# A change to a kernel

A Trainium2 kernel in raw Bass. Each change is traced through the code before it is run; then its result is given, and at the end why.

## The inputs

The reference program's inputs, by name, type and shape:

~~~text
x: float32 [6250, 256]
src: int32 [100000]
dst: int32 [100000]
edge_weight: float32 [100000]
L0_gnn_W0: float32 [256, 256]
L0_gnn_b0: float32 [256]
L0_gnn_g0: float32 [256]
L0_gnn_beta0: float32 [256]
L0_gnn_W1: float32 [256, 256]
L0_gnn_b1: float32 [256]
L0_gnn_g1: float32 [256]
L0_gnn_beta1: float32 [256]
L0_ffn_Wr: float32 [256, 8]
L0_ffn_br: float32 [8]
L0_ffn_ln_g: float32 [8, 256]
L0_ffn_ln_b: float32 [8, 256]
L0_ffn_W1: float32 [8, 256, 1024]
L0_ffn_b1: float32 [8, 1024]
L0_ffn_W2: float32 [8, 1024, 256]
L0_ffn_b2: float32 [8, 256]
L1_gnn_W_self: float32 [256, 256]
L1_gnn_b_self: float32 [256]
L1_gnn_W_msg: float32 [256, 256]
L1_gnn_b_msg: float32 [256]
L1_gnn_ln_gamma: float32 [256]
L1_gnn_ln_beta: float32 [256]
L1_ffn_attention_mask: float32 [8, 1, 1, 512]
L1_ffn_wr: float32 [256, 1]
L1_ffn_br: float32 [1]
L1_ffn_w1: float32 [256, 1024]
L1_ffn_b1: float32 [1024]
L1_ffn_w2: float32 [1024, 256]
L1_ffn_b2: float32 [256]
~~~

## The kernel

This version passes the check below. Parts that the changes do not touch are left out, as marked.

~~~python
from contextlib import ExitStack
import numpy as np
import concourse.bass as bass
from concourse import mybir
ALU = mybir.AluOpType
ACT = mybir.ActivationFunctionType
AX = mybir.AxisListType.X
F32 = mybir.dt.float32
BF16 = mybir.dt.bfloat16
F16 = mybir.dt.float16
U16 = mybir.dt.uint16
I32 = mybir.dt.int32
P = 128
# ... lines 14 to 24 left out
PAIR = 2
# ... lines 26 to 29 left out
HALF, QUARTERS = 4, 4
CH = EC
PLAN = HALF * QUARTERS
SPLIT = 8
GC = CH // SPLIT
LAYERS = SPLIT // 2
SEGS = SPLIT * NT
BIG = CH // PAIR
PIECES = -(-(BIG + SEGS) // PLAN) * PLAN
COLUMNS = PAIR * PIECES
AHEAD = 2 * HALF * PAIR
REACH = GC // PAIR + NT
MID = EC // 2
# ... lines 43 to 58 left out
BATCH = 7
BATCHES = GC // BATCH
assert CH % SU == 0 and EU == 2 * PAIR and HALF * PAIR < EU * LAG and LAG < GROUPS and GC % PAIR == 0 and CH * P >= E and CH < 1 << 10 and 2 * PIECES < 1 << 13
assert SPLIT * GC == CH and MID % GC == 0 and GC <= P and BATCHES * BATCH == GC and BATCHES % 2 == 0 and LAST < P
# ... lines 63 to 65 left out
class Chain:
    def __init__(self, eng, sem):
        self.eng, self.sem, self.n, self.base = eng, sem, 0, 0
    def done(self, ins):
        ins.then_inc(self.sem, 1)
        self.n += 1
    def settle(self, but=0):
        self.eng.wait_ge(self.sem, self.base + self.n - but)
    def link(self, ins):
        self.done(ins)
# ... lines 76 to 81 left out
def gate(eng, sem, value, passed):
    eng.wait_ge(sem, value)
# ... lines 84 to 88 left out
class Program:
    def __init__(self, nc, ctx):
        self.nc, self.ctx, self.names, self.stage = nc, ctx, 0, ""
    def sb(self, name, shape, dt=F32, ctx=None):
        return (ctx or self.ctx).enter_context(self.nc.sbuf_tensor(self.stage + name, shape, dt))
    def ps(self, name, shape, ctx):
        return ctx.enter_context(self.nc.psum_tensor(self.stage + name, shape, F32))
    def sem(self, name, ctx):
        return self.nc.alloc_semaphore(self.stage + name)
def sort_edges_and_normalize(p, io, dram):
    nc = p.nc
    with ExitStack() as ctx:
# ... lines 101 to 106 left out
        ones_row = p.plan[:, 0:GC // 2].bitcast(F16)
# ... lines 108 to 111 left out
        before = p.sb("before16", [P, P], F16, ctx)
        before_twice = p.plan[0:NT, GC:GC + TWICE].bitcast(F32)
# ... lines 114 to 129 left out
        hot = lambda ap: ap.rearrange("p (c m) -> p c m", c=BATCH)
        in_ranks = ranks[:].rearrange("p k c -> p (k c)")
        in_mask = mask[:].rearrange("p u c -> p (u c)").bitcast(F32)
        lane_hot = [hot(in_ranks[:, slot * BATCH * P:(slot + 1) * BATCH * P]) for slot in range(SLOTS - 1)]
        lane_hot.append(hot(in_mask[:, 0:BATCH * P]))
        col_hot, values = ([hot(take(BATCH * GC)) for slot in range(SLOTS)] for k in range(2))
        edge_lane, edge_col = [take(EC), p.rec1[:, 0, :]], [take(EC), p.rec1[:, 1, :]]
        edge_rec = [p.edge_row[:].bitcast(F32), p.edge_weight[:, EC:2 * EC]]
        placed = [p.ps(f"placed{k}", [P, 2, 512], ctx) for k in range(2)]
        counted = p.ps("counted", [P, 2, 512], ctx)
        small = p.ps("small", [P, 512], ctx)
        psw = [p.ps("psw", [P, 512], ctx), counted[:, 1, :]]
        s = lambda name: p.sem(name, ctx)
# ... lines 143 to 155 left out
        group_out = [placed[0][:, h, 0:GC] for h in range(2)]
        PER = 2 * BATCHES
        def columns_at(i, h, b):
            return bass.ds(2 * GC * i + GC * h + BATCH * b, BATCH)
        def wide(ap, width):
            return ap.unsqueeze(2).to_broadcast([P, BATCH, width])
        AHEAD = 2
        @block.gpsimd
        def _(pool):
# ... lines 165 to 168 left out
            c.done(nc.gpsimd.iota(p.iota[:], [[1, P]], base=0, channel_multiplier=0,
# ... lines 170 to 177 left out
            nc.gpsimd.iota(p.chunk_no[:], [[1, PIECES]], base=0, channel_multiplier=0,
                           allow_small_or_imprecise_dtypes=True).then_inc(s_const, 1)
            nc.gpsimd.iota(p.part_no[:], [[0, 1]], base=0, channel_multiplier=1,
                           allow_small_or_imprecise_dtypes=True).then_inc(s_const, 1)
            nc.gpsimd.iota(p.node_no[:], [[P, NT]], base=0, channel_multiplier=1,
                           allow_small_or_imprecise_dtypes=True).then_inc(s_const, 1)
        @block.scalar
        def _(act):
# ... lines 186 to 194 left out
            def whole(i, h):
                act.wait_ge(s_placed, SLOTS + PER * i + BATCHES * (h + 1))
                nc.scalar.activation(p.edge_local[:, bass.ds(2 * GC * i + GC * h, GC)], group_out[h],
                                     ACT.Copy).then_inc(s_whole, 1)
            def weigh(i, h, b):
# ... lines 200 to 202 left out
                for j in range(BATCH):
                    at = bass.ds(2 * GC * i + GC * h + BATCH * b + j, 1)
# ... lines 205 to 213 left out
        def _(sp):
            def load(out, source, sem):
                for a, b in ((0, EVEN), (EVEN, EROWS)):
                    sp.dma_start(out[a:b, :], source[a * EC:b * EC].rearrange("(p c) -> p c", c=EC)).then_inc(sem, 16)
                sp.dma_start(out[EROWS:EROWS + 1, 0:ETAIL],
                             source[EROWS * EC:E].rearrange("(a c) -> a c", a=1)).then_inc(sem, 16)
# ... lines 220 to 248 left out
        def _(pe):
            def place():
                with pe.Fori(0, LAYERS) as i:
                    for h in range(2):
                        pe.wait_ge(s_whole, 2 * i + h + 1)
                        for b in range(BATCHES):
# ... lines 255 to 257 left out
                            for j in range(BATCH):
                                mm = nc.tensor.matmul(group_out[h], lane_hot[slot][:, j, :], values[slot][:, j, :],
                                                      start=(b == 0 and j == 0),
                                                      stop=(b == BATCHES - 1 and j == BATCH - 1))
                            mm.then_inc(s_placed, 1)
            def count(k):
                for t in range(NT):
                    pe.wait_ge(s_mask, NT * k + t + 1)
                    for half in range(2):
                        mm = nc.tensor.matmul(counted[0:TWICE, half, 0:MID], strip[:, NT - 1 - t:NT - 1 - t + TWICE],
                                              mask[:, t % U, half * MID:(half + 1) * MID],
# ... lines 269 to 273 left out
            def rank(k):
                pe.wait_ge(s_base, k + 1)
                for t in range(NT):
# ... lines 277 to 280 left out
                    for half in range(2):
                        cols, out = slice(half * MID, (half + 1) * MID), slots[turns[t % U]][:, half, :]
                        nc.tensor.matmul(out, before[:], mask[:, t % U, cols], start=True, stop=False)
                        mm = nc.tensor.matmul(out, chosen[:, t:t + 1].to_broadcast([TWICE, P]), base[0:TWICE, cols],
# ... lines 285 to 305 left out
        def _(dve):
            c = Chain(dve, s_dve)
            M = TWICE
            def count(k):
                with dve.Fori(0, STEPS) as i:
                    for u in range(U):
                        t = U * i + u
                        dve.wait_ge(s_counted, NT * k + t + 1)
                        nc.vector.tensor_scalar(mask[:, u, :], win[:], p.iota[:, bass.ds(t, 1)], None,
                                                ALU.is_equal).then_inc(s_mask, 1)
                dve.wait_ge(s_counted, U + NT * (k + 1))
                by_group = lambda ap: ap[0:M, :].rearrange("p (g c) -> p g c", g=SPLIT)
                for g in range(SPLIT):
                    half, at = divmod(g * GC, MID)
                    c.done(nc.vector.tensor_tensor_scan(running[0:M, g * GC:(g + 1) * GC], ones_row[0:M, :],
                                                        counted[0:M, half, at:at + GC], 0.0, ALU.mult, ALU.add))
                c.settle()
                nc.vector.tensor_copy(full[0:M, :], by_group(running)[:, :, GC - 1]).then_inc(s_full, 1)
# ... lines 324 to 329 left out
                for h, rows_of in enumerate((slice(0, 64), slice(64, M))):
                    bounds = p.bounds[rows_of, k, :, :]
                    of = lambda ap: ap[rows_of, 0:SPLIT].rearrange("p (b h) -> p b h", h=2)[:, :, h]
                    c.link(nc.vector.tensor_scalar(bounds[:, :, 0], p.chunk_no[rows_of, 0:LAYERS], float(2 * GC * P),
                                                   float(h * GC * P), ALU.mult, ALU.add))
# ... lines 335 to 337 left out
                c.link(nc.vector.tensor_tensor(by_group(base_i), by_group(running),
                                               start[0:M, :].unsqueeze(2).to_broadcast([M, SPLIT, GC]), ALU.add))
# ... lines 340 to 344 left out
            def rank(k):
                def make(t, u):
                    nc.vector.tensor_scalar(mask[:, u, :], win[:], p.iota[:, bass.ds(t, 1)], None,
                                            ALU.is_equal).then_inc(s_again, 1)
# ... lines 349 to 376 left out
            def place():
                with dve.Fori(0, LAYERS) as i:
                    for h in range(2):
                        for b in range(BATCHES):
                            slot, n, at = (BATCHES * h + b) % SLOTS, PER * i + BATCHES * h + b, columns_at(i, h, b)
                            dve.wait_ge(s_placed, n + 1)
                            nc.vector.tensor_tensor(col_hot[slot], p.chunk_no[:, 0:GC].unsqueeze(1).to_broadcast([P, BATCH, GC]),
                                                    wide(edge_col[0][:, at], GC), ALU.is_equal).then_inc(s_col, 1)
                            nc.vector.tensor_tensor(lane_hot[slot], p.iota[:].unsqueeze(1).to_broadcast([P, BATCH, P]),
                                                    wide(edge_lane[0][:, at], P), ALU.is_equal).then_inc(s_lane, 1)
# ... lines 387 to 423 left out
            with dve.Fori(0, STEPS) as i:
                for u in range(U):
                    norm.take(flat(xb[:, bass.ds(U * i + u, 1), :]), U * i + u).then_inc(s_dve, 1)
# ... lines 427 to 431 left out
class RowNorm:
    def __init__(self, p, ctx, room=None):
        self.p = p
        tag = f"n{p.names}"
        p.names += 1
        sizes = {"stats": [P, NT, 6], "mean": [P, NT], "half": [P, NT], "var": [P, NT], "rstd": [P, NT], "shift": [P, NT]}
        self.stats, self.mean, self.half, self.var, self.rstd, self.shift = room.rooms if room else (
            p.sb(tag + name, size, F32, ctx) for name, size in sizes.items())
        self.rooms = (self.stats, self.mean, self.half, self.var, self.rstd, self.shift)
        self.s_var = p.sem(tag + "s_var", ctx)
        self.s_std = p.sem(tag + "s_std", ctx)
        self.s_shift, self.s_by_dve, self.s_by_act = (p.sem(tag + x, ctx) for x in ("s_shift", "s_by_dve", "s_by_act"))
    def take(self, row, t):
        return self.p.nc.vector.bn_stats(self.stats[:, bass.ds(t, 1), :].rearrange("p a s -> p (a s)"), row)
    def finish(self, dve, c, part=0, t=slice(0, NT), shift=False):
        v, st = self.p.nc.vector, self.stats[:, t, :]
        mean, half, var, rstd = (x[:, t] for x in (self.mean, self.half, self.var, self.rstd))
        c.done(v.tensor_tensor(mean, st[:, :, 1], st[:, :, 4], ALU.add))
        c.done(v.tensor_tensor(half, st[:, :, 1], st[:, :, 4], ALU.subtract))
# ... lines 451 to 453 left out
        c.done(v.tensor_tensor(half, half, half, ALU.mult))
        c.done(v.tensor_scalar(var, var, 4.0 / D, None, ALU.mult))
        c.settle()
        c.link(v.tensor_tensor(var, var, half, ALU.add))
# ... lines 458 to 469 left out
    def apply(self, dve, buf, out):
# ... lines 471 to 473 left out
        with dve.Fori(0, STEPS) as i:
            for u in range(self.BY_DVE):
                t = bass.ds(U * i + u, 1)
                v.tensor_scalar(flat(out[:, t, :]), flat(buf[:, t, 0:D]), self.mean[:, t], self.rstd[:, t],
                                ALU.subtract, ALU.mult).then_inc(self.s_by_dve, 1)
    def apply_rest(self, act, buf, out):
        act.wait_ge(self.s_shift, 1)
        with act.Fori(0, STEPS) as i:
            for u in range(self.BY_DVE, U):
                t = bass.ds(U * i + u, 1)
# ... lines 484 to 492 left out
def send_steps(sp, made, dram, buf, sem):
    with sp.Fori(0, STEPS) as i:
        for counted, per in made:
            sp.wait_ge(counted, per * i + per)
        sp.dma_start(dram[bass.ds(P * U * i, P * U), :].rearrange("(t p) d -> p t d", p=P),
                     buf[:, bass.ds(U * i, U), 0:D]).then_inc(sem, 16)
class Binning:
    def __init__(self, p, ctx, bins, chunks):
        self.p, self.bins, self.chunks = p, bins, chunks
        tag = f"b{p.names}"
        p.names += 1
        self.count = p.sb(tag + "count", [P, bins], F32, ctx)
        self.start = p.sb(tag + "start", [P, bins], F32, ctx)
        self.total = p.sb(tag + "total", [P, 2 * bins + 2], F32, ctx)
        self.total_i = p.sb(tag + "total_i", [P, bins + 1], I32, ctx)
        self.full = p.sb(tag + "full", [P, bins + 1], F32, ctx)
        self.cum = p.sb(tag + "cum", [P, bins], F32, ctx)
        self.onesb = p.sb(tag + "onesb", [P, bins], F32, ctx)
        self.ended = p.sb(tag + "ended", [P, chunks], F32, ctx)
        self.ps = p.ps(tag + "ps", [P, 512], ctx)
        self.psrow = p.ps(tag + "psrow", [P, 1024], ctx)
        self.s_count = p.sem(tag + "s_count", ctx)
        self.s_sums = p.sem(tag + "s_sums", ctx)
        self.s_whole = p.sem(tag + "s_whole", ctx)
        self.s_cum = p.sem(tag + "s_cum", ctx)
        self.s_ended = p.sem(tag + "s_ended", ctx)
        self.s_row = p.sem(tag + "s_row", ctx)
    def products(self, pe, k, count, s_count):
        p, nc, B = self.p, self.p.nc, self.bins
        pe.wait_ge(s_count, k + 1)
        nc.tensor.matmul(self.ps[:, 0:B], p.before[:], self.count[:], start=True, stop=True)
        nc.tensor.matmul(self.ps[:, 64:64 + B], p.ones[:], self.count[:], start=True, stop=True)
        nc.tensor.matmul(self.ps[0:B, 128:129], self.count[:], p.ones[:, 0:1], start=True, stop=True).then_inc(self.s_sums, 1)
        pe.wait_ge(self.s_whole, k + 1)
        nc.tensor.matmul(self.ps[0:B, 192:193], p.upto[0:B, 0:B], self.full[0:B, B:B + 1],
# ... lines 528 to 534 left out
    def starts(self, dve, c, k, shift, chunk):
# ... lines 536 to 540 left out
        c.done(nc.vector.tensor_copy(self.start[:], self.ps[:, 0:B]))
        c.done(nc.vector.tensor_scalar(self.total[:, 0:B], self.ps[:, 64:64 + B], float(chunk - 1), None, ALU.add))
        c.done(nc.vector.tensor_scalar(self.total[0:B, B:B + 1], self.ps[0:B, 128:129], float(chunk - 1), None, ALU.add))
# ... lines 544 to 551 left out
        c.link(nc.vector.tensor_scalar(self.cum[:], self.cum[:], float(chunk), -1.0, ALU.mult, ALU.add))
        c.link(nc.vector.tensor_tensor(self.start[:], self.start[:], self.cum[:], ALU.add))
    def table(self, dve, c, k, row):
        p, nc, B, M = self.p, self.p.nc, self.bins, self.chunks
        dve.wait_ge(self.s_cum, k + 1)
        c.link(nc.vector.tensor_copy(self.total[0:B, B + 1:B + 2], self.ps[0:B, 192:193]))
        nc.vector.tensor_scalar(self.ended[0:B, :], p.chunk_no[0:B, 0:M], self.total[0:B, B + 1:B + 2], None,
                                ALU.is_ge).then_inc(self.s_ended, 1)
        dve.wait_ge(self.s_row, k + 1)
        c.link(nc.vector.tensor_scalar(row[0:1, 0:M], self.psrow[0:1, 0:M], float(B - 1), None, ALU.min))
def at_least_one(eng, value, most):
    register = eng.alloc_register()
    eng.reg_alu(register, value, 1, ALU.max)
    return eng.snap(register, min_val=1, max_val=most)
HOSTED = LAYERS * 2 * BATCHES
HOT_SLOTS = 3
BEHIND = 2
def place_turns():
    col = [m * 23 // 14 for m in range(HOSTED)]
# ... lines 571 to 578 stand in the diff
        parts = [room[:, a:z] for a, z in zip(starts, starts[1:])]
        self.tiles_used = -(-starts[-1] // D)
        assert self.tiles_used <= NT - 1
        hot = lambda ap: ap.rearrange("p (c m) -> p c m", c=BATCH)
        self.lane_hot = [hot(ap) for ap in parts[0:HOT_SLOTS]]
        self.col_hot = [hot(ap) for ap in parts[HOT_SLOTS:HOT_SLOTS + 2]]
        self.values = [ap.rearrange("p (c f m) -> p c f m", c=BATCH, f=2) for ap in parts[HOT_SLOTS + 2:]]
        self.out = [p.ps(f"hosted{k}", [P, 512], ctx)[:, 0:2 * GC] for k in range(2)]
        self.lane, self.col = p.rec1[:, 0, :], p.rec1[:, 1, :]
        self.fields = [p.edge_weight[:, EC:2 * EC], p.edge_weight[:, 0:EC]]
        self.s_lane, self.s_col, self.s_scaled, self.s_placed, self.s_whole, self.s_back = (
            p.sem("h_" + x, ctx) for x in ("s_lane", "s_col", "s_scaled", "s_placed", "s_whole", "s_back"))
    def make_columns(self, dve, m):
# ... lines 592 to 604 stand in the diff
        if b == 0 and group >= 2:
            pe.wait_ge(self.s_whole, group - 1)
        pe.wait_ge(self.s_lane, m + 1)
        pe.wait_ge(self.s_scaled, m + 1)
        for j in range(BATCH):
            mm = self.p.nc.tensor.matmul(self.out[group % 2], self.lane_hot[m % HOT_SLOTS][:, j, :],
                                         self.values[m % HOT_SLOTS][:, j, :, :].rearrange("p f m -> p (f m)"),
                                         start=(b == 0 and j == 0), stop=(b == BATCHES - 1 and j == BATCH - 1))
        mm.then_inc(self.s_placed, 1)
    def act(self, act, h1):
        p, nc = self.p, self.p.nc
        def weigh(m):
            act.wait_ge(self.s_col, m + 1)
            if m >= HOT_SLOTS:
                act.wait_ge(self.s_placed, m - HOT_SLOTS + 1)
            for j in range(BATCH):
                for f, field in enumerate(self.fields):
                    last = nc.scalar.activation(self.values[m % HOT_SLOTS][:, j, f, :], self.col_hot[m % 2][:, j, :], ACT.Copy,
                                                scale=field[:, BATCH * m + j:BATCH * m + j + 1])
            last.then_inc(self.s_scaled, 1)
        def whole(group):
            act.wait_ge(self.s_placed, BATCHES * (group + 1))
            nc.scalar.activation(p.rec1[:, :, GC * group:GC * (group + 1)],
                                 self.out[group % 2].rearrange("p (f c) -> p f c", f=2), ACT.Copy).then_inc(self.s_whole, 1)
        LATE = 1
        for m in range(HOSTED):
            weigh(m)
            if m >= BATCHES and m % BATCHES == LATE:
                whole(m // BATCHES - 1)
        whole(SPLIT - 1)
        act.wait_ge(self.s_placed, HOSTED)
        act.dma_start(p.xb[:, 0:self.tiles_used, :], tiles(h1, 0, self.tiles_used)).then_inc(self.s_back, 16)
        act.wait_ge(self.s_back, 16)
def sum_over_edges(p, source, order, weighted, fresh, own=None, centre=(), hosts=False):
    nc, v = p.nc, p.nc.vector
    with ExitStack() as ctx:
        counts_too = fresh and not weighted
        cols = D + 1 if counts_too else D
        fields = 2 if weighted else 1
        got = p.sb("got", [P, SU, cols], F32, ctx)
        got_pairs = got[:].rearrange("p (w r) d -> p w r d", r=PAIR)
        onehot = p.sb("onehot", [P, AHEAD, P], F32, ctx)
        spare = p.sb("spare", [P, 4], F32, ctx)
        now = p.sb("now", [P, 2, 2, HALF * PAIR], F32, ctx) if weighted else None
        if not counts_too:
            banks = [p.ps(f"sums{i}", [P, 512], ctx) for i in range(4)]
            sums = [[banks[2 * half + j // 2][:, j % 2 * D:(j % 2 + 1) * D] for j in range(HALF)]
                    for half in range(2)]
# ... lines 653 to 659 stand in the diff
        s_ready, s_built, s_onehot, s_sum = s("s_ready"), s("s_built"), s("s_onehot"), s("s_sum")
        s_landed, s_free = s("s_landed"), s("s_free")
        if centre:
            middle = p.sb("middle", [P, len(centre)], F32, ctx)
            s_totals, s_middle, s_centred = s("s_totals"), s("s_middle"), s("s_centred")
        if own is not None:
            own_rhs, own_biases = own
            own_row, own_flip, own_bias = p.moe_b2[:, 0:2, :], p.moe_b2[:, 2:4, :], p.moe_b2[0:1, 4, :]
            ps_flip = [p.ps(f"own_ps_flip{q}", [P, 512], ctx) for q in range(2)]
            ps_own = [p.ps(f"own_ps{q}", [P, 512], ctx) for q in range(2)]
            banks = banks + ps_flip + ps_own
            s_put, s_flip, s_copied, s_own, s_taken, s_kept = (
                s("own_" + x) for x in ("s_put", "s_flip", "s_copied", "s_own", "s_taken", "s_kept"))
        plan = p.plan[0:1, 0:PIECES // PLAN * (PLAN + QUARTERS)].rearrange("a (g v) -> a g v", v=PLAN + QUARTERS)
        freed = p.plan[0:1, PIECES // PLAN * (PLAN + QUARTERS):]
        if fresh:
            room = p.acc[:].rearrange("p t d -> p (t d)")
            at = 0
            M = TWICE
# ... lines 679 to 682 left out
            dense = [take(CH), p.rec1[:, 1, :]][0:fields]
# ... lines 684 to 687 left out
            dense_flip = [take(SPLIT * P, GC) for k in range(fields)]
            chunk, above, below = (take(PIECES) for k in range(3))
            pick, inside = [take(PIECES, GC) for r in range(PAIR)], [take(PIECES) for r in range(PAIR)]
# ... lines 691 to 701 left out
            cell, cell_i = p.sb("cell", [P, 6 * LAYERS + 1 + 2 * PAIR], F32, ctx), p.sb("cell_i", [P, 2 * LAYERS], I32, ctx)
            minus, halved = ([cell[:, 6 * LAYERS + 1 + PAIR * n + r:6 * LAYERS + 2 + PAIR * n + r] for r in range(PAIR)]
# ... lines 704 to 710 left out
            def wide(n):
                return [banks[2 * n + h][:, 0:z - a] for h, (a, z) in enumerate(parts)]
            def by_column(table):
                return table[:, 0:COLUMNS].rearrange("p (n r) -> p n r", r=PAIR)
            count_row = banks[7][0:1, 0:CH // EU]
# ... lines 716 to 718 left out
        def over_steps(eng, step):
            if hosted:
                for i in range(STEPE):
                    step(i, None)
            elif own is None:
# ... lines 724 to 731 left out
        def _(sp):
            if fresh:
                sp.wait_ge(s_plan, 3)
            def step(i):
                _, used = nc.values_load_multi_w_load_instructions(
                    freed[:, bass.ds(GROUPS * i, GROUPS)], (mybir.EngineType.SP,), min_val=0, max_val=PIECES // HALF,
                    skip_runtime_bounds_check_because="the table counts groups of four pieces, from one up")
                for h in range(GROUPS):
                    if not (isinstance(i, int) and h < LAG):
                        sp.wait_ge(s_sum, at_least_one(sp, used[h], PIECES // HALF))
# ... lines 742 to 747 left out
        def _(act):
            if fresh:
                for k in range(fields):
                    act.wait_ge(s_turned, k + 1)
                    for n in range(2):
                        nc.scalar.activation(dense_flip[k][:, 512 * n:512 * (n + 1)], banks[2 * k + n][0:GC, :],
                                             ACT.Copy).then_inc(s_kept_flip, 1)
                def clear(a, b):
                    nc.scalar.activation(room[:, a:b], p.eps[:].to_broadcast([P, b - a]), ACT.Copy,
# ... lines 757 to 773 left out
            def step(t, q):
                rows_of = flat(p.xb[:, bass.ds(t, 1), :])
# ... lines 776 to 783 left out
            if hosted:
                hosted.act(act, source)
        @block.gpsimd
        def _(pool):
            if counts_too:
# ... lines 789 to 791 left out
            for g in range(CH // EU):
                if g >= GROUPS:
                    pool.wait_ge(s_free, g - GROUPS + 1)
                for c in range(EU * g, EU * (g + 1)):
                    pool.indirect_dma_start(got[:, c % SU, 0:D], None, source,
                                            bass.IndirectOffsetOnAxis(ap=p.edge_row[:, c:c + 1], axis=0)
                                            ).then_inc(s_got[g % GROUPS], 16)
        @block.tensor
        def _(pe):
            if fresh:
                def turn(k):
                    for g in range(SPLIT):
                        last = nc.tensor.transpose(banks[2 * k + g // 4][0:GC, g % 4 * P:(g % 4 + 1) * P],
                                                   dense[k][:, g * GC:(g + 1) * GC], p.ident[:])
                    last.then_inc(s_turned, 1)
                pe.wait_ge(s_dense, 1)
                for k in range(fields):
                    turn(k)
                pe.wait_ge(s_layer, 1)
                pe.wait_ge(s_kept_flip, 2 * fields)
                for bank in banks[0:6]:
# ... lines 813 to 827 left out
                pe.wait_ge(s_pick, PAIR * SPLIT)
                for g, (first, end) in enumerate(reach):
                    for k in range(fields):
                        for r in range(PAIR):
                            for out, (a, z) in zip(wide(PAIR * k + r), parts):
# ... lines 833 to 840 left out
            def step(i, q):
                turn = flat(plan[:, bass.ds(i, 1), :])
                _, where = nc.values_load_multi_w_load_instructions(
                    turn[:, 0:PLAN], (mybir.EngineType.PE,), min_val=0, max_val=SU // PAIR - 1,
                    skip_runtime_bounds_check_because="the plan holds remainders by SU // PAIR")
# ... lines 846 to 848 left out
                for k in range(QUARTERS):
                    pe.wait_ge(s_landed, at_least_one(pe, need[k], CH // EU))
                    pe.wait_ge(s_onehot, QUARTERS * i + k + 1)
                    pe.wait_ge(s_added[HALF - 1], QUARTERS * i + k + 1)
                    for j in range(HALF):
                        pair = got_pairs[:, bass.ds(where[k * HALF + j], 1), :, :].rearrange("p a r d -> p (a r) d")
                        for r in range(PAIR):
                            mm = nc.tensor.matmul(sums[k % 2][j], onehot[:, ((k % 2) * HALF + j) * PAIR + r, :],
                                                  pair[:, r, :], start=(r == 0), stop=(r == PAIR - 1))
                    mm.then_inc(s_sum, 1)
                    if hosted:
                        for m, turn_of in enumerate(place_turns()[2]):
                            if turn_of == QUARTERS * i + k:
                                hosted.place(pe, m)
# ... lines 863 to 877 left out
        def _(dve):
            def unpack(c):
                whole = p.rec1[:, 0, :] if weighted else p.edge_local[:, 0:CH]
# ... lines 881 to 885 left out
            def segments(c):
# ... lines 887 to 890 left out
                number = p.chunk_no[0:M, :]
# ... lines 892 to 896 left out
                for r in range(PAIR):
                    c.done(v.tensor_scalar(minus[r], p.part_no[:], -1.0, -float(P * r), ALU.mult, ALU.add))
                    c.done(v.tensor_scalar(halved[r], p.part_no[:], -float(r), 1.0 / PAIR, ALU.add, ALU.mult))
# ... lines 900 to 904 left out
                c.done(v.scalar_tensor_tensor(out=at_start, in0=number[:, 0:L], scalar=float(2 * NT), in1=whole[:, :, 0],
                                              op0=ALU.mult, op1=ALU.add))
                c.done(v.scalar_tensor_tensor(out=at_end, in0=number[:, 0:L], scalar=float(2 * NT), in1=whole[:, :, 1],
                                              op0=ALU.mult, op1=ALU.add))
                for b in range(L):
                    c.done(v.tensor_scalar(groups[b], number[:, 0:CH // EU], float(EU // PAIR), float(EU // PAIR - 1), ALU.mult, ALU.add))
# ... lines 911 to 917 left out
                for b in range(L):
                    if b >= 2:
                        dve.wait_ge(s_low, b - 1)
                    v.tensor_scalar(ended[b % 2], number, at_end[:, b:b + 1], None, ALU.is_ge).then_inc(s_ended, 1)
                    if b >= 2:
                        dve.wait_ge(s_high, b - 1)
                    v.tensor_scalar(started[b % 2], number, at_start[:, b:b + 1], None, ALU.is_ge).then_inc(s_started, 1)
            def tiles_of_pieces(c):
                tile = p.tile_of[0][0:1, 0:PIECES]
                dve.wait_ge(s_tiles, LAYERS)
                for source, (a, b) in zip(wide(0), parts):
                    c.done(v.tensor_tensor(chunk[:, a:b], p.chunk_no[:, a:b], source, ALU.subtract))
                    c.done(v.tensor_scalar(tile[:, a:b], source[0:1, :], float(SEGS - 1), None, ALU.min))
                c.done(v.memset(freed[:, 0:LAG], 1))
                c.done(v.tensor_scalar(freed[:, LAG:], p.chunk_no[0:1, 0:CH // EU - LAG], float(EU // PAIR),
                                       float(EU // PAIR - 1), ALU.mult, ALU.add))
# ... lines 934 to 937 left out
                for out, n in ((above, 1), (below, 2)):
                    for source, (a, b) in zip(wide(n), parts):
                        c.done(v.scalar_tensor_tensor(out=out[:, a:b], in0=chunk[:, a:b], scalar=float(PAIR * P), in1=source,
                                                      op0=ALU.mult, op1=ALU.subtract))
                c.settle()
                for g, (first, end) in enumerate(reach):
                    for r in range(PAIR):
                        v.tensor_scalar(pick[r][:, first:end], chunk[0:GC, first:end], -float(GC // PAIR * g),
                                        halved[r][0:GC, :], ALU.add, ALU.is_equal).then_inc(s_pick, 1)
# ... lines 947 to 949 left out
                dve.wait_ge(s_pick, PAIR * SPLIT)
# ... lines 951 to 954 left out
            def plans(c):
                numbers = chunk[0:1, :]
                c.done(v.tensor_single_scalar(freed[:, LAG:], freed[:, LAG:], 2, ALU.arith_shift_right))
                c.link(v.tensor_scalar(row_i, numbers, float((1 << 16) * PAIR // SU + 1), None, ALU.mult))
                v.tensor_scalar(freed[:, LAG:], freed[:, LAG:], 1.0, None, ALU.add).then_inc(s_plan, 1)
                c.link(v.tensor_single_scalar(row_i, row_i, 16, ALU.arith_shift_right))
                v.scalar_tensor_tensor(out=plan[:, :, 0:PLAN], in0=row_i.rearrange("a (g v) -> a g v", v=PLAN),
                                       scalar=-float(SU // PAIR), in1=numbers.rearrange("a (g v) -> a g v", v=PLAN),
                                       op0=ALU.mult, op1=ALU.add).then_inc(s_plan, 1)
                dve.wait_ge(s_plan, 2)
                last = numbers.rearrange("a (g q j) -> a g q j", q=QUARTERS, j=HALF)[:, :, :, HALF - 1]
                quarter = row_i[:, 0:PIECES // HALF].rearrange("a (g q) -> a g q", q=QUARTERS)
# ... lines 967 to 969 left out
                for r in range(PAIR):
                    c.done(v.tensor_scalar(inside[r], above, minus[r], None, ALU.is_ge))
                c.settle()
                for r in range(PAIR):
# ... lines 974 to 977 left out
                for r in range(PAIR):
                    for n, (a, b) in enumerate(parts):
                        c.done(v.scalar_tensor_tensor(out=by_column(p.edge_local)[:, a:b, r], in0=wide(r)[n], scalar=1.0,
                                                      in1=inside[r][:, a:b], op0=ALU.add, op1=ALU.mult))
                        if weighted:
                            c.done(v.tensor_copy(by_column(p.edge_weight)[:, a:b, r], wide(PAIR + r)[n]))
                c.done(v.memset(p.edge_local[:, COLUMNS:], 0.0))
                if weighted:
                    c.done(v.memset(p.edge_weight[:, COLUMNS:], 0.0))
                c.settle()
                v.tensor_scalar(p.edge_local[:], p.edge_local[:], 1.0, None, ALU.subtract).then_inc(s_placed, 1)
                dve.wait_ge(s_placed, 1)
            TURN = HALF * PAIR
            def build(half, c, built):
                out = onehot[:, half * TURN:(half + 1) * TURN, :]
                if weighted:
                    v.tensor_copy(now[:, half, 0, :], p.edge_local[:, bass.ds(c, TURN)]).then_inc(s_built, 1)
                    v.tensor_copy(now[:, half, 1, :], p.edge_weight[:, bass.ds(c, TURN)]).then_inc(s_built, 1)
                    dve.wait_ge(s_built, 2 * built)
                    for j in range(TURN):
# ... lines 998 to 1004 stand in the diff
            if weighted:
                v.tensor_tensor(own_bias, own_biases[0][0:1, :], own_biases[1][0:1, :], ALU.add).then_inc(s_ready, 1)
            elif counts_too:
                v.memset(got[:, :, D:D + 1], 1.0).then_inc(s_ready, 1)
            if fresh:
                c = Chain(dve, s_dve)
                unpack(c)
# ... lines 1012 to 1017 stand in the diff
            if not fresh:
                v.memset(p.acc[:], 0.0).then_inc(s_added[HALF - 1], 1)
            else:
                v.memset(spare[:, 2:4], 0.0).then_inc(s_added[HALF - 1], 1)
                dve.wait_ge(s_zeroed, 4)
            def step(g):
                _, tile_regs = nc.values_load_multi_w_load_instructions(
                    p.tile_of[0][0:1, bass.ds(PLAN * g, PLAN)], (mybir.EngineType.DVE,),
                    min_val=0, max_val=NT - 1,
                    skip_runtime_bounds_check_because="the table counts the tiles that ended, and is cut at NT - 1")
                for k in range(QUARTERS):
                    turn = QUARTERS * g + k + 1
                    if not hosted:
                        turn = dve.snap(turn)
                    dve.wait_ge(s_sum, turn)
                    for j in range(HALF):
                        if j == 0:
                            dve.wait_ge(s_added[HALF - 1], turn + 1)
                        else:
                            dve.wait_ge(s_added[j - 1], turn)
                        a = p.acc[:, bass.ds(tile_regs[k * HALF + j], 1), 0:cols].rearrange("p a d -> p (a d)")
                        v.tensor_tensor(a, a, sums[k % 2][j], ALU.add).then_inc(s_added[j], 1)
                    build(k % 2, PAIR * PLAN * g + (k + 2) * TURN, turn + 2)
                    if hosted:
                        for n, make in enumerate((hosted.make_columns, hosted.make_lanes)):
# ... lines 1043 to 1045 left out
            if hosted:
# ... lines 1047 to 1052 left out
class Project:
    def __init__(self, p, ctx, rhs, cols, put, take, then):
        self.p, self.rhs, self.cols, self.put, self.take, self.then = p, rhs, cols, put, take, then
        n = len(rhs)
        self.slots = p.sb("pr_rows", [P, U, n, D], F32, ctx)
        self.flip = p.sb("pr_flip", [P, U, n * D], F32, ctx)
        self.spare = p.sb("pr_spare", [P, 6], F32, ctx)
        self.ps_flip = [p.ps(f"pr_psflip{i}", [P, 512], ctx) for i in range(4)]
        self.ps_out = [p.ps(f"pr_psout{i}", [P, 512], ctx) for i in range(4)]
        self.s_put, self.s_flip, self.s_copied, self.s_out, self.s_taken = (
            p.sem(f"pr_{x}", ctx) for x in ("s_put", "s_flip", "s_copied", "s_out", "s_taken"))
# ... lines 1064 to 1072 left out
    def dve(self, dve, c):
        p, n = self.p, len(self.rhs)
        follows = self.then is not None
        def put(t, u):
            for ins in self.put(t, [self.slots[:, u, k, :] for k in range(n)]):
                ins.then_inc(self.s_put, 1)
# ... lines 1079 to 1136 left out
def gnn_dense(p, wk, mean_of_edges, row_bias, gamma, beta, func, residual, copy, left=None, shift=True, counted=False):
    nc, v = p.nc, p.nc.vector
    with ExitStack() as ctx:
# ... lines 1140 to 1148 left out
        ps_flip = [p.ps(f"g_psflip{i}", [P, 512], ctx) for i in range(BANKS)]
        ps_out = [p.ps(f"g_psout{i}", [P, 512], ctx) for i in range(BANKS)]
        s = lambda name: p.sem("g_" + name, ctx)
# ... lines 1152 to 1188 left out
        def _(act):
# ... lines 1190 to 1219 left out
            if residual is not None:
# ... lines 1221 to 1223 left out
                elif shift:
# ... lines 1225 to 1284 left out
def route_to_experts(p):
    nc, v = p.nc, p.nc.vector
    with ExitStack() as outer:
        logits = p.sb("r_logits", [P, NT, EX], F32, outer)
        with ExitStack() as ctx:
# ... lines 1290 to 1293 left out
            ps_flip = [p.ps(f"r_psflip{i}", [P, 512], ctx) for i in range(4)]
            ps_out = [p.ps(f"r_psout{i}", [P, 512], ctx) for i in range(4)]
            s_dve, s_columns, s_flip, s_copied, s_out, s_taken, s_total, s_base = (
                p.sem("r_" + x, ctx) for x in ("s_dve", "s_columns", "s_flip", "s_copied", "s_out", "s_taken",
# ... lines 1298 to 1336 left out
            def _(dve):
# ... lines 1338 to 1341 left out
                wide = lambda ap: ap.unsqueeze(2).to_broadcast([P, NT, EX])
                across = lambda ap: ap.unsqueeze(1).to_broadcast([P, NT, EX])
# ... lines 1344 to 1361 left out
        with ExitStack() as ctx:
# ... lines 1363 to 1370 left out
            s_dve, s_gap, s_exp = (p.sem("r2_" + n, ctx) for n in ("s_dve", "s_gap", "s_exp"))
            block = ctx.enter_context(nc.Block())
            def wide(ap):
                return ap.unsqueeze(2).to_broadcast([P, NT, EX])
# ... lines 1375 to 1382 left out
            def _(dve):
                c = Chain(dve, s_dve)
                c.link(v.tensor_scalar(expert[:, 0, :], p.iota[:, 0:EX], -float(EX), None, ALU.add))
                c.link(v.tensor_copy(expert[:, 1:NT, :], expert[:, 0:1, :].to_broadcast([P, NT - 1, EX])))
# ... lines 1387 to 1394 left out
                for k, hot in enumerate((hot0, hot1)):
                    c.link(v.tensor_reduce(top[k][:], values[:], AX, ALU.max))
                    c.link(v.tensor_tensor(tmp[:], values[:], wide(top[k][:]), ALU.is_equal))
                    c.link(v.tensor_tensor(tmp[:], tmp[:], expert[:], ALU.mult))
                    c.link(v.tensor_reduce(first[:], tmp[:], AX, ALU.min))
                    c.link(v.tensor_tensor(hot[:], expert[:], wide(first[:]), ALU.is_equal))
# ... lines 1401 to 1429 left out
def dispatch(p, into, places, choices):
    nc = p.nc
    with ExitStack() as ctx:
        s_sent = p.sem("d_s_sent", ctx)
# ... lines 1434 to 1442 left out
        def _(pool):
            limit = last_index(pool, places - 1)
            for t in range(NT):
# ... lines 1446 to 1450 left out
                for k in range(choices):
                    pool.indirect_dma_start(into[0:places, :], bass.IndirectOffsetOnAxis(ap=p.place_i[:, k, t:t + 1], axis=0),
# ... lines 1453 to 1455 left out
def combine(p, source, choices, share, norm, sent, normed):
    nc, v = p.nc, p.nc.vector
    with ExitStack() as ctx:
        got = p.sb("c_got", [P, U, TOP, D], F32, ctx)
        s = lambda name: p.sem("c_" + name, ctx)
# ... lines 1461 to 1491 left out
        def _(pool):
            for t in range(NT):
                if t >= U:
                    pool.wait_ge(s_used, t - U + 1)
                for k in range(choices):
                    pool.indirect_dma_start(got[:, t % U, k, :], None, source,
                                            bass.IndirectOffsetOnAxis(ap=p.place_i[:, k, t:t + 1], axis=0)
# ... lines 1499 to 1504 left out
def ffn(p, source, result, count, weights, experts, func):
    nc, v = p.nc, p.nc.vector
    W1, W2, b1, b2 = weights
    with ExitStack() as ctx:
# ... lines 1509 to 1521 left out
        ps_x = [p.ps(f"f_ps_x{i}", [P, KB, FT], ctx) for i in range(2)]
        ps_h = [p.ps(f"f_ps_h{i}", [P, 2, FT], ctx) for i in range(HB // 2)]
        ps_y = [p.ps(f"f_ps_y{i}", [P, 2, D], ctx) for i in range(2)]
        s = lambda name: p.sem("f_" + name, ctx)
# ... lines 1526 to 1541 left out
        def expert(eng, t):
            return eng.value_load(p.tile_plan[0:1, bass.ds(t, 1), 0], min_val=0, max_val=EX - 1)
        @block.sync
        def _(sp):
            x_dram = source.rearrange("(t p c) d -> t p c d", p=P, c=2)
            y_dram = result[0:count * FT, :].rearrange("(t p c) d -> t p c d", p=P, c=2)
            def at(ap, t):
                return ap[bass.ds(t, 1)].rearrange("a p c d -> (a p) c d")
            def load_x(t, k):
                sp.dma_start(xin[:, k, :, :], at(x_dram, t)).then_inc(s_x[k], 16)
            def plan(t, n):
                _, values = nc.values_load_multi_w_load_instructions(
                    p.tile_plan[0:1, bass.ds(t, n), :].rearrange("a n v -> a (n v)"), (mybir.EngineType.SP,),
                    min_val=0, max_val=EX - 1,
                    skip_runtime_bounds_check_because="the plan holds expert numbers below EX and zeros and ones")
                return [values[2 * j:2 * j + 2] for j in range(n)]
            def load_w1(k, e, new):
                sp.dma_start(w1[:, k, :, :], W1[bass.ds(e, 1)].rearrange("a (b p) h -> (a p) b h", p=P),
                             cond=new).then_inc(s_w1[k], 16)
            def load_w2(k, e, new):
                sp.dma_start(w2[:, k, :, :], W2[bass.ds(e, 1)].rearrange("a (b p) d -> (a p) b d", p=P),
# ... lines 1563 to 1653 left out
        def _(act):
            def tile(t, k, uses, left):
                if experts:
                    e = expert(act, t)
                for j in range(HB):
                    bias = flat(b1[:, bass.ds(e, 1), j:j + 1]) if experts else b1[:, j:j + 1]
# ... lines 1660 to 1664 left out
        def _(dve):
            def evacuate(t, k, uses):
# ... lines 1667 to 1669 left out
                for kb in range(KB):
                    if experts:
                        ins = v.tensor_scalar(xT[:, k, kb, :], ps_x[k][:, kb, :], p.ln_g[:, kb, bass.ds(e, 1)],
                                              p.ln_b[:, kb, bass.ds(e, 1)], ALU.mult, ALU.add)
                    else:
                        ins = v.tensor_copy(xT[:, k, kb, :], ps_x[k][:, kb, :])
                    ins.then_inc(s_xT, 1)
# ... lines 1677 to 1679 left out
            def tile(t, k, uses, left):
# ... lines 1681 to 1687 left out
                for blk in range(2):
                    bias = flat(b2[:, bass.ds(e, 1), :]) if experts else b2[:]
                    v.tensor_tensor(y[:, k, blk, :], ps_y[k][:, blk, :], bias, ALU.add).then_inc(s_y, 1)
            over_tiles(dve, tile)
def modulate_half(p, pair, out, wr, weights):
    nc, v = p.nc, p.nc.vector
    with ExitStack() as outer:
# ... lines 1695 to 1698 left out
        s_weights, s_base, s_kept = (p.sem("h_" + n, outer) for n in ("s_weights", "s_base", "s_kept"))
        with ExitStack() as ctx:
            junk = p.sb("h_junk", [P, D], F32, ctx)
            s_dots = p.sem("h_s_dots", ctx)
# ... lines 1703 to 1739 left out
        with ExitStack() as ctx:
# ... lines 1741 to 1745 left out
            many = p.edge_local[:, 0:WAYS * NT].rearrange("p (w t) -> p w t", w=WAYS)
            nums, enough, steps_up = (p.sb("h_" + n, [P, WAYS], F32, ctx)
                                              for n in ("nums", "enough", "steps_up"))
            ps_n = p.ps("h_ps_n", [P, 512], ctx)
            s_dve, s_n, s_sum, s_hot, s_found = (p.sem("h2_" + n, ctx) for n in ("s_dve", "s_n", "s_sum", "s_hot", "s_found"))
# ... lines 1751 to 1758 left out
            ps_found = p.ps("h_ps_found", [P, 512], ctx)
# ... lines 1760 to 1786 left out
            def _(dve):
# ... lines 1788 to 1801 left out
                c.done(v.tensor_scalar(pad[:], p.iota[:, 0:MOD_COLS], float(P), p.part_no[:, 0:1], ALU.mult, ALU.add))
# ... lines 1803 to 1807 left out
                c.done(v.tensor_copy(five[:, :, 1], p.part_no[:, 0:1].to_broadcast([P, NT])))
# ... lines 1809 to 1813 left out
                def search(r, values, first):
                    c.link(v.memset(at, first))
                    for n in range(ROUNDS):
                        step = float((WAYS + 1) ** (ROUNDS - 1 - n))
                        c.link(v.tensor_scalar(steps_up[:], p.iota[:, 1:WAYS + 1], step, at, ALU.mult, ALU.add))
                        c.link(v.tensor_tensor(many, values.unsqueeze(1).to_broadcast([P, WAYS, NT]),
                                               steps_up[:].unsqueeze(2).to_broadcast([P, WAYS, NT]), ALU.is_ge))
# ... lines 1821 to 1831 left out
                c.done(v.tensor_scalar(tie[:], high[:], at, None, ALU.is_equal))
# ... lines 1833 to 1840 left out
                v.tensor_scalar(tie[:], low[:], at, None, ALU.is_equal).then_inc(s_n, 1)
# ... lines 1842 to 1865 left out
                for i in range(STEPS):
                    t = slice(U * i, U * i + U)
                    c.done(v.tensor_tensor(column_hot[:, t, :], p.iota[:, 0:MOD_COLS].unsqueeze(1).to_broadcast([P, U, MOD_COLS]),
                                           high[:, t].unsqueeze(2).to_broadcast([P, U, MOD_COLS]), ALU.is_equal))
                    c.done(v.tensor_tensor(lane_hot[:, t, :], p.iota[:].unsqueeze(1).to_broadcast([P, U, P]),
                                           low[:, t].unsqueeze(2).to_broadcast([P, U, P]), ALU.is_equal))
                    c.settle()
                    v.tensor_tensor(carried[i], column_hot[:, t, :].unsqueeze(2).to_broadcast([P, U, 5, MOD_COLS]),
                                    five[:, t, :].unsqueeze(3).to_broadcast([P, U, 5, MOD_COLS]), ALU.mult).then_inc(s_hot, 1)
# ... lines 1875 to 1885 left out
        with ExitStack() as ctx:
# ... lines 1887 to 1893 left out
            ps_x = [p.ps(f"f_ps_x{i}", [P, KB, FT], ctx) for i in range(2)]
            ps_h = [p.ps(f"f_ps_h{i}", [P, 2, FT], ctx) for i in range(HB // 2)]
            ps_y = [p.ps(f"f_ps_y{i}", [P, 2, D], ctx) for i in range(2)]
            s = lambda name: p.sem("f_" + name, ctx)
# ... lines 1898 to 1903 left out
            def _(pool):
                limit = last_index(pool, N - 1)
                for t in range(MOD_TILES):
                    for blk in range(2):
                        pool.indirect_dma_start(held(t)[:, blk, :, :].rearrange("p k d -> p (k d)"), None, pair,
                                                bass.IndirectOffsetOnAxis(ap=token[:, 2 * t + blk:2 * t + blk + 1], axis=0)
# ... lines 1910 to 2005 left out
        p.ident, p.before, p.upto, p.ones, p.iota = (p.sb(n, [P, P]) for n in ("ident", "before", "upto", "ones", "iota"))
        p.chunk_no, p.part_no, p.node_no = p.sb("chunk_no", [P, PIECES]), p.sb("part_no", [P, 1]), p.sb("node_no", [P, NT])
# ... lines 2008 to 2010 left out
        p.edge_local, p.edge_weight = (p.sb(n, [P, COLUMNS + AHEAD]) for n in ("edge_local", "edge_weight"))
# ... lines 2012 to 2073 left out
~~~

## The check

Each version is built for the chip and then run in the instruction-level simulator with its race detector on. The run must end, and the outputs must be finite and agree with the reference within bounds. A version can fail by a data race, a semaphore race, a deadlock, NaN or inf, wrong values, a read of memory that it has not written, or a refusal by the build. The simulator fills memory that was never written with NaN and refuses most reads of bytes that still belong to an earlier tile. The race detector takes semaphore waits and drains, with what follows from them, as order. Queue order serves between TensorE's matmuls and transposes, except in the row-tile case below; on another engine it does not order a compute instruction's write after an earlier compute instruction's read, whatever the distance. It also counts as data races, when nothing orders them, two engines on one PSUM bank and 32-partition quadrant, reads included; two matmuls from different row tiles of one tiling mode into one bank and quadrant; and two Pool instructions in which different Q7 cores both read or both write the same 16 partitions, the cores being counted from each operand's start partition. A wait on an engine's compute instruction covers its earlier compute instructions. Most reads of SBUF or PSUM bytes last written under another tensor's name are refused, padding included.

## Change 1, to the kernel above

~~~diff
--- before.py
+++ after.py
@@ -571,8 +571,8 @@
     lane = [(46 * m + 23) // 28 for m in range(HOSTED)]
     return col, lane, [max(a, b) + BEHIND for a, b in zip(col, lane)]
 class HostedPlacing:
-    def __init__(self, p, ctx):
-        self.p = p
+    def __init__(self, p, ctx, numbers):
+        self.p, self.numbers = p, numbers
         room = p.xb[:].rearrange("p t d -> p (t d)")
         widths = HOT_SLOTS * [BATCH * P] + 2 * [BATCH * GC] + HOT_SLOTS * [2 * BATCH * GC]
         starts = [sum(widths[:n]) for n in range(len(widths) + 1)]
@@ -592,13 +592,13 @@
         if m >= 2:
             dve.wait_ge(self.s_scaled, m - 1)
         at = self.col[:, BATCH * m:BATCH * (m + 1)].unsqueeze(2).to_broadcast([P, BATCH, GC])
-        numbers = self.p.chunk_no[:, 0:GC].unsqueeze(1).to_broadcast([P, BATCH, GC])
+        numbers = self.numbers[:, 0:GC].unsqueeze(1).to_broadcast([P, BATCH, GC])
         self.p.nc.vector.tensor_tensor(self.col_hot[m % 2], numbers, at, ALU.is_equal).then_inc(self.s_col, 1)
     def make_lanes(self, dve, m):
         if m >= HOT_SLOTS:
             dve.wait_ge(self.s_placed, m - HOT_SLOTS + 1)
         at = self.lane[:, BATCH * m:BATCH * (m + 1)].unsqueeze(2).to_broadcast([P, BATCH, P])
-        numbers = self.p.iota[:].unsqueeze(1).to_broadcast([P, BATCH, P])
+        numbers = self.numbers.unsqueeze(1).to_broadcast([P, BATCH, P])
         self.p.nc.vector.tensor_tensor(self.lane_hot[m % HOT_SLOTS], numbers, at, ALU.is_equal).then_inc(self.s_lane, 1)
     def place(self, pe, m):
         group, b = divmod(m, BATCHES)
@@ -653,7 +653,10 @@
         else:
             banks = [p.ps(f"sums{i}", [P, 512], ctx) for i in range(8)]
             sums = [[banks[half * HALF + j][:, 0:cols] for j in range(HALF)] for half in range(2)]
-        hosted = HostedPlacing(p, ctx) if hosts else None
+        if not weighted:
+            numbers = (banks[7][:, 3 * P:4 * P] if counts_too else p.ps("numbers", [P, 512], ctx)[:, 0:P])
+            s_numbers = p.sem("s_numbers", ctx)
+        hosted = HostedPlacing(p, ctx, numbers) if hosts else None
         s = lambda name: p.sem(name, ctx)
         s_got = [s(f"s_got{h}") for h in range(GROUPS)]
         s_added = [s(f"s_added{j}") for j in range(HALF)]
@@ -998,7 +1001,7 @@
                         ins = v.tensor_scalar(out[:, j, :], p.iota[:], now[:, half, 0, j:j + 1], now[:, half, 1, j:j + 1],
                                               ALU.is_equal, ALU.mult)
                 else:
-                    number = p.iota[:].unsqueeze(1).to_broadcast([P, TURN, P])
+                    number = numbers.unsqueeze(1).to_broadcast([P, TURN, P])
                     local = p.edge_local[:, bass.ds(c, TURN)].unsqueeze(2).to_broadcast([P, TURN, P])
                     ins = v.tensor_tensor(out, number, local, ALU.is_equal)
                 ins.then_inc(s_onehot, 1)
@@ -1012,6 +1015,9 @@
                 segments(c)
                 tiles_of_pieces(c)
                 plans(c)
+            if not weighted:
+                v.tensor_copy(numbers, p.iota[:]).then_inc(s_numbers, 1)
+                dve.wait_ge(s_numbers, 1)
             for k in range(2):
                 build(k, k * TURN, k + 1)
             v.memset(spare[:, 0:2], 0.0).then_inc(s_added[HALF - 1], 1)
~~~

### Trace

1. The diff, hunk by hunk.
- Hunk 1: `HostedPlacing.__init__` takes and stores `numbers`.
- Hunk 2: `make_columns` reads `self.numbers[:, 0:GC]` instead of `p.chunk_no[:, 0:GC]`, and `make_lanes` reads `self.numbers` instead of `p.iota`. Outputs `col_hot`, `lane_hot` and the semaphores are unchanged.
- Hunk 3: for `not weighted`, `numbers` is PSUM: `banks[7][:, 384:512]` when `counts_too`, else columns 0:128 of a new `[P, 512]` tensor `numbers`. New semaphore `s_numbers`.
- Hunk 4: the unweighted `build` takes `in0` from `numbers` instead of `p.iota`.
- Hunk 5: VectorE copies `p.iota` into `numbers`, increments `s_numbers` and waits for 1, before the first two `build` calls.

2. Which calls take which path? `counts_too = fresh and not weighted`. A fresh unweighted call has eight banks and uses the `banks[7]` alias. A call that is neither fresh nor weighted has four `sums` banks plus the new tensor. A weighted call never binds `numbers`, so `hosts=True` with `weighted` would fail at build. The call sites are left out. The printed code is consistent with an unweighted host: `HostedPlacing` writes `p.rec1` and reads `edge_weight` as preparation for a later stage.

3. Does PSUM still fit? The non-fresh unweighted path takes 4 `sums` banks, 1 `numbers` bank and 2 `hosted` banks, which is 7 of 8. With `own`, four more would give 9 even without hosting. `own_bias` is filled only under `if weighted:`, which ties `own` to the weighted call, where no new bank is taken. The `counts_too` path allocates nothing new and stays at 8, so the space holds.

4. Are the operands legal? The copy writes fp32 into PSUM from VectorE, a 4-byte write. Each `is_equal` has one PSUM input (`numbers`) and one SBUF input (`at` or `local`). The Trainium skill, page "PSUM — Partial Sum Buffer", allows VectorE one tensor input from PSUM, and each of the three instructions has exactly one. The broadcast is a step of 0 in a later dimension, with partitions still taken from dim 0.

5. Do the values match? `p.iota` is filled with `[[1, P]], base=0, channel_multiplier=0`, giving 0..127 on every partition. `p.chunk_no` uses `[[1, PIECES]]` with the same base. The assert `GC <= P` makes `numbers[:, 0:GC]` equal to `chunk_no[:, 0:GC]`. The copy is followed by `dve.wait_ge(s_numbers, 1)`, so `build`, `make_columns` and `make_lanes` all read written bytes, under the tensor's own name.

6. Does anything overwrite `banks[7][:, 384:512]`? `sums[1][3]` is `banks[1 * 4 + 3][:, 0:cols]`, bank 7, with `cols = D + 1`. The other branch packs two `D`-wide sums into 512 columns, so `D <= 256` and `cols <= 257 < 384`. The bytes are disjoint. `start=(r == 0)` clears written-bits over the bank, not data, so the numbers survive. `count_row = banks[7][0:1, 0:CH // EU]` belongs to the planning phase. The copy comes after `plans(c)`, whose last lines wait on `s_placed`, and the lines that write `count_row` are left out.

7. Bank 7 is therefore shared: TensorE writes it on odd quarters, and every `build` on the `counts_too` path now reads it on all four quadrants. The check counts two engines on one bank and quadrant as a race even on disjoint columns. The question is whether each `build` is ordered against the writes of `sums[1][3]`.

TensorE, global quarter n = `QUARTERS * i + k`, waits for `s_onehot >= n + 1` and `s_added[3] >= n + 1`. It writes banks `(n % 2) * 4 + j` and increments `s_sum` to n + 1.

VectorE before the loop: `build(0)` takes `s_onehot` to 1 and `build(1)` takes it to 2. The two memsets take `s_added[3]` to 1 and then 2. In quarter n it waits for `s_sum >= n + 1`, does four adds that take `s_added[3]` to n + 3, then builds and takes `s_onehot` to n + 3.

8. The first trips.
- TensorE n = 0 needs `s_onehot >= 1` and `s_added[3] >= 1`. The first memset follows the copy and both builds, and a wait on an engine's compute instruction covers its earlier compute instructions. The copy and the two opening builds are thus ordered before all loop matmuls.
- TensorE n = 1 needs `s_onehot >= 2` and `s_added[3] >= 2`, both supplied before the VectorE loop. It writes banks 4 to 7 straight after n = 0, subject only to `s_landed`.
- VectorE n = 0 waits for `s_sum >= 1`, which covers only the matmuls of n = 0. It adds from banks 0 to 3, then runs `build(0, 2 * TURN, 3)`, which reads `banks[7][:, 384:512]`.

Does any wait separate that build from the n = 1 matmuls into bank 7? The build's waits are `s_sum >= 1` and the `s_added` chain of VectorE's own adds, and the unweighted branch adds none. TensorE n = 1 never waits for `s_onehot >= 3`. `s_landed` reports the landing of gathered rows, and no printed line makes it depend on this build. Neither access precedes the other, so the read and the write on bank 7 are unordered on all 128 partitions.

9. A middle trip and the last. VectorE n = 2 builds after `s_sum >= 3` and takes `s_onehot` to 5, while TensorE n = 3 needs only `s_onehot >= 4` and writes bank 7. Every even quarter repeats this, up to the last even one. Odd quarters are clean: the build at n = 1 follows `s_sum >= 2`, and the next write of bank 7, at n = 3, waits for its `s_onehot` value 4. Before the change, `build` read only SBUF, which is why the overlap was harmless.

10. Is the `counts_too` path in use? Several lines serve it alone: the eight-bank branch, `v.memset(got[:, :, D:D + 1], 1.0)`, `p.edge_local[:, 0:CH]` in `unpack`, and a GpSimd branch. `sort_edges_and_normalize` fills `p.edge_local` in that layout through `whole`. The call itself is left out, but the printed code points to a fresh unweighted call.

11. The remaining places. In the non-fresh path, `numbers` has a bank of its own that only VectorE touches. Hosted matmuls write `hosted0` and `hosted1`, and ScalarE reads only those. `s_numbers` has one increment and one wait for 1, so no other increment can meet it. If the hosting call is the fresh one, `make_columns` and `make_lanes` add more reads of bank 7 of the same kind.

12. Weighing. Space, operand rules, values and first writes close on printed lines. The bank 7 conflict between the even-quarter `build` and the next odd quarter's `sums[1][3]` matmuls lacks an ordering wait on every schedule, from quarter 0 on. A build refusal would come earlier, but it depends on call sites that are left out, and no printed line shows one. The forecast is a data race, a PSUM bank conflict between VectorE and TensorE.

Verdict before the run: it fails with a data race (chance of passing: 7 in 100).

### Result

The version failed with a data race.

~~~text
PsumBankConflict: PSUM bank conflict (core 0): DVE READ(sum0_sums7) and the earlier PE WRITE(sum0_sums7) both use PSUM bank 7, partitions 0-31, and nothing orders them: the earlier instruction is PE instruction #1467 and engine DVE is only synchronized with PE instructions through #1459.
Prior Instruction I-7200 :  PE Matmult out=[dt.float32@sum0_sums7_set:[[512, 128], [1, 257]]] in=[dt.float32@sum0_got_set:R[PE_tmp_7198][[7196, 128], [1, 257]], dt.float32@sum0_onehot_set+1920:[[2048, 128], [1, 128]]] start_tensor_calc=False stop_tensor_calc=True tile_size=(128, 128) tile_position=(0, 0)  update:S[sum0_s_sum]++1
Current Instruction I-7548 : DVE TensorTensor out=[dt.float32@sum0_onehot_set:[[2048, 128], [1, 1024]]] in=[dt.float32@sum0_sums7_set+384:[[512, 128], [0, 8], [1, 128]], dt.float32@edge_local_set:R[DVE_tmp_7555][[1584, 128], [1, 8], [0, 128]]] op=AluOpType.is_equal  update:S[sum0_s_onehot]++1
~~~

## Trying a fix

Step 8 found it: PE #1467, the last matmul of quarter 1, writes `sum0_sums7`; quarter 0's `build` reads its columns from 384, and `s_sum` covers PE only through #1459. The repair must keep each build's numbers out of banks that TensorE may be writing.

~~~diff
--- before.py
+++ after.py
@@ -655,7 +655,8 @@
             sums = [[banks[half * HALF + j][:, 0:cols] for j in range(HALF)] for half in range(2)]
         if not weighted:
-            numbers = (banks[7][:, 3 * P:4 * P] if counts_too else p.ps("numbers", [P, 512], ctx)[:, 0:P])
+            numbers = ([banks[half * HALF + HALF - 1][:, 3 * P:4 * P] for half in range(2)] if counts_too
+                       else [p.ps("numbers", [P, 512], ctx)[:, 0:P]])
             s_numbers = p.sem("s_numbers", ctx)
-        hosted = HostedPlacing(p, ctx, numbers) if hosts else None
+        hosted = HostedPlacing(p, ctx, numbers[0]) if hosts else None
         s = lambda name: p.sem(name, ctx)
         s_got = [s(f"s_got{h}") for h in range(GROUPS)]
@@ -1002,5 +1003,5 @@
                                               ALU.is_equal, ALU.mult)
                 else:
-                    number = numbers.unsqueeze(1).to_broadcast([P, TURN, P])
+                    number = numbers[half % len(numbers)].unsqueeze(1).to_broadcast([P, TURN, P])
                     local = p.edge_local[:, bass.ds(c, TURN)].unsqueeze(2).to_broadcast([P, TURN, P])
                     ins = v.tensor_tensor(out, number, local, ALU.is_equal)
@@ -1017,6 +1018,7 @@
                 plans(c)
             if not weighted:
-                v.tensor_copy(numbers, p.iota[:]).then_inc(s_numbers, 1)
-                dve.wait_ge(s_numbers, 1)
+                for held in numbers:
+                    v.tensor_copy(held, p.iota[:]).then_inc(s_numbers, 1)
+                dve.wait_ge(s_numbers, len(numbers))
             for k in range(2):
                 build(k, k * TURN, k + 1)
~~~

Quarter n's build now reads bank 3 or 7 of its own half: `s_sum >= n + 1` orders it after that half's matmuls, and the half's next writer, quarter n + 2, waits for `s_onehot >= n + 3`, which this build supplies. No bank is added, and 257 columns stay below 384. The remaining risk is bank 3: its planning values must be consumed before the copy, and the numbers must survive `start`. The settled chain and the bits-only clear make passing likely. Chance of passing: 85 in 100.

The patched version passed the check.

The run confirms the ordering: the patched version, which was not run on a chip, passes, and the numbers in banks 3 and 7, which are written after planning, survive `start`. That nothing else still uses bank 3 at the copy rested in part on planning lines that are left out; the passing run bears it out. The patch cures the fault. It adds no wait between the engines and gives up no part of the change; it costs a second copy and 128 columns of bank 3. The hunk for the hosted path was not tested alone, and the printed code shows no other place to mend.

## Why change 1 failed

The rule is one engine at a time per PSUM bank and 32-partition quadrant, even on disjoint columns. It comes from the check and from the Trainium skill, "PSUM — Partial Sum Buffer". That page reports status 1004 and mostly wrong reads, so a chip would be harmed where the two overlap (not run). Before the change, `build` read `p.iota` in SBUF, and `s_sum` and `s_added` ordered the adds from bank 7.

The trace in hindsight. Step 8 decided it, and the counts of step 7 that it rests on hold.

Step 10 inferred the fresh unweighted call without its call site. The 257 columns in the message confirm it, and give `D` = 256, the bound of step 6. Steps 2 and 3 also rested on left-out call sites, and the build accepted them. Step 8's claim on `s_landed` rested on printed lines alone; the message shows that no order arises there.

The doubt in step 11 closes by count: a `counts_too` host would need 8 + 2 = 10 of 8 banks. The `count_row` doubt of step 6 closes by the run, since the patched version still copies into bank 7 after planning and passes.

To carry over. When a change puts an operand of one engine into spare columns of a PSUM bank that another engine uses, check that semaphore waits or drains order each access to it, reads included, against each access of the other engine to the same bank and 32-partition quadrant. Look first at double-buffered loops where TensorE runs one turn ahead, since disjoint columns give no protection.
